# A change to a kernel

A Trainium2 kernel in raw Bass. Each change is traced through the code before it is run; then its result is given, and at the end why.

## The inputs

From the reference program:

~~~python
kernel_name = 'mk_flamingo_gated_d2_seqx_r8_74a391'
~~~

The reference program's inputs, by name, type and shape:

~~~text
x: float32 [8, 128, 128]
ctx_1024: float32 [8, 120, 128]
g_xattn: float32 [2]
g_ffn: float32 [2]
L0_xattn_ln_gamma: float32 [128]
L0_xattn_ln_beta: float32 [128]
L0_xattn_w_q: float32 [128, 1024]
L0_xattn_w_kv: float32 [128, 2048]
L0_xattn_w_out: float32 [1024, 128]
L0_xattn_b_out: float32 [128]
L0_xattn_gate: float32 [1]
L0_ffn_gate_w: float32 [128, 8]
L0_ffn_gate_b: float32 [8]
L0_ffn_w1: float32 [8, 128, 256]
L0_ffn_b1: float32 [8, 256]
L0_ffn_w2: float32 [8, 256, 128]
L0_ffn_b2: float32 [8, 128]
L1_xattn_Wq: float32 [128, 128]
L1_xattn_bq: float32 [128]
L1_xattn_Wk: float32 [128, 128]
L1_xattn_bk: float32 [128]
L1_xattn_Wv: float32 [128, 128]
L1_xattn_bv: float32 [128]
L1_ffn_Wr1: float32 [128, 32]
L1_ffn_br1: float32 [32]
L1_ffn_Wr2: float32 [32, 8]
L1_ffn_br2: float32 [8]
L1_ffn_Ws1: float32 [128, 512]
L1_ffn_bs1: float32 [512]
L1_ffn_Ws2: float32 [512, 128]
L1_ffn_bs2: float32 [128]
L1_ffn_We1: float32 [8, 128, 512]
L1_ffn_be1: float32 [8, 512]
L1_ffn_We2: float32 [8, 512, 128]
L1_ffn_be2: float32 [8, 128]
~~~

## The kernel

This version passes the check below. Parts that the changes do not touch are left out, as marked.

~~~python
import concourse.bass as bass
from concourse import mybir
from contextlib import ExitStack
F32 = mybir.dt.float32
F32R = mybir.dt.float32r
BF16 = mybir.dt.bfloat16
I32 = mybir.dt.int32
U32 = mybir.dt.uint32
ALU = mybir.AluOpType
ACT = mybir.ActivationFunctionType
AX = mybir.AxisListType.X
BANKS = 8
EPS = 1e-5
def flamingo_kernel(nc: bass.Bass, t, out: bass.AP):
    B, TOK, C = t["x"].shape
    SK = t["ctx_1024"].shape[1]
    INNER = t["L0_xattn_w_q"].shape[1]
    DH = 64
    H = INNER // DH
    CH = INNER // 128
    N = B * TOK
    HALF = N // 2
    HB = B // 2
    KHALF = HB * SK
    SCALE0 = float(DH) ** -0.5
    SCALE1 = float(C) ** -0.5
    E = t["L0_ffn_w1"].shape[0]
# ... lines 28 to 30 left out
    HC1 = HID1 // 128
    R1 = t["L1_ffn_Wr1"].shape[1]
    HG = 4
    GROUPS = H // HG
    STEPS = B * GROUPS
    TILES = 2 * HALF // 128 + E - 1
# ... lines 37 to 42 stand in the diff
    LT, LPV, LY = 3, 4, 7
    X0, X0N = "x", "x normed"
    schedule = []
# ... lines 46 to 71 stand in the diff
    unit_at = {unit: u for u, unit in enumerate(units)}
    chunks_of = {1: HC0, 3: HC1}
    def add_units(mine, between):
        rest = list(between)
# ... lines 76 to 120 left out
    def with_gaps(items, after):
        return [part for item in items for part in ([[item], []] if item[0] in after else [[item]])]
    rest = add_units(expert_units(1, 0)[n_tail:], one_by_one(
        [("stats", 1, 1), ("xhat", 1, 1), ("k1", 0), ("xT", 1, 1), ("logits", 1, 1), ("top", 1, 1), ("v1", 0),
         ("hot", 1, 1), ("weights", 1, 1), ("k1", 1), ("v1", 1), ("wT", 1, 1), ("b2", 1, 1)]))
    attend1 = {p: with_gaps(norm_items(2, p) + [("q1", p), ("s1", p), ("pT1", p), ("o1", p)], ("xhat", "s1"))
# ... lines 127 to 156 stand in the diff
    fill_at = {}
    fills_of_bank = [0] * BANKS
    def plan(key, bank):
        fill_at[key] = (bank, fills_of_bank[bank])
# ... lines 161 to 166 left out
    for item in schedule:
        if item[0] in FILLS and 0 <= step < STEPS + LY - 1:
# ... lines 169 to 171 left out
        elif item[0] in FILLS:
            plan(item, turn % 6)
            turn += 1
        elif item[0] in ("down", "dnt"):
# ... lines 176 to 188 left out
    with ExitStack() as ctx:
        def sb(name, shape, dt=F32):
            return ctx.enter_context(nc.sbuf_tensor(f"{name}_sb", shape, dt))
        def sem(name):
            return ctx.enter_context(nc.semaphore(name))
        bank = [ctx.enter_context(nc.psum_tensor(f"bank{i}", [128, 512], F32)) for i in range(BANKS)]
        bank_full = [sem(f"bank_full{i}") for i in range(BANKS)]
        bank_read = [sem(f"bank_read{i}") for i in range(BANKS)]
        def ps(key):
            return bank[fill_at[key][0]]
        def full(key):
            return bank_full[fill_at[key][0]]
        def read(key):
            return bank_read[fill_at[key][0]]
        def wait_full(eng, key):
            b, n = fill_at[key]
            eng.wait_ge(bank_full[b], n + 1)
        def wait_read(eng, key):
            b, n = fill_at[key]
            eng.wait_ge(bank_read[b], n + 1)
# ... lines 209 to 217 left out
        xhat = sb("xhat", [128, B, C])
        xnT = sb("xnT", [C, N])
# ... lines 220 to 229 left out
        b2_0 = sb("b2_0", [E, C])
        b2_1 = sb("b2_1", [E, C])
# ... lines 232 to 238 stand in the diff
        bv_row = sb("bv_row", [SK, C])
        bs2_row = sb("bs2_row", [128, C])
# ... lines 241 to 245 left out
        ident = sb("ident", [128, 128])
        iota_e = sb("iota_e", [128, E])
        minus_half = sb("minus_half", [128, B])
        stats = sb("stats", [128, B, 6])
# ... lines 250 to 252 left out
        logits = sb("logits", [128, B, E])
# ... lines 254 to 257 left out
        top = sb("top", [128, B, 8])
# ... lines 259 to 272 left out
        hot = sb("hot", [128, 2, B, E])
# ... lines 274 to 276 left out
        p0_ring = sb("p0", [128, 4, HG, SK])
        negmax = sb("negmax", [128, 2, HG])
        sum0 = sb("sum0", [128, 2, HG])
        recip0 = sb("recip0", [128, 2, HG])
        p0 = [p0_ring[:, (i + 2) % 4] for i in range(4)]
# ... lines 282 to 284 left out
        with ExitStack() as turn1:
            qT = sb1("qT", [128, CH, N])
# ... lines 287 to 290 left out
        tile_w1_0 = sb("tile_w1", [C, TILES, HID1])
        xs_0 = sb("xs_0", [128, TILES, C])
        be1 = sb("be1", [E, HID1])
        before_m = sb("before_m", [128, 128], BF16)
        ones_m = sb("ones_m", [128, 128], BF16)
# ... lines 296 to 304 stand in the diff
        slot_of = sb("slot_of", [128, HB, E])
# ... lines 306 to 311 stand in the diff
        tile_hot = sb("tile_hot", [E, TILES])
        bias_t = sb("bias_t", [128, 2, HC1, TILES])
        comb_w = sb("comb_w", [128, B, 2])
        hT = sb("hT", [128, 2, HC1, HALF])
# ... lines 316 to 319 left out
        pT1 = sb("pT1", [SK, B, 128])
# ... lines 321 to 331 left out
        xs_1 = w_kv[:, 0:TILES * C].rearrange("p (j c) -> p j c", c=C)
        x_rows = (xs_0[:], xs_1)
        y_of = [home.rearrange("p (k b c) -> p k b c", k=2, c=C)
                for home in (w_out[:].rearrange("p k c -> p (k c)"), w_q[:, :])]
# ... lines 336 to 342 stand in the diff
        split_turn = {0: 0, 1: 2, 3: 4}
        parts = {
# ... lines 345 to 351 left out
        for name in ("ctx_0", "ctx_1", "x", "w_v", "w_k", "w_q", "w_out", "cols", "w1", "w2", "we1", "we2", "wqkv1",
                     "router", "rows", "b_out", "gates", "be1", "xs_clear"):
            loaded[name] = sem(f"loaded_{name}")
        zeroed = sem("zeroed")
        ident_ready = sem("ident_ready")
        consts_ready = sem("consts_ready")
        exps0_ready = sem("exps0_ready")
        bias0_ready = sem("bias0_ready")
        recip_ready = sem("recip_ready")
        tanh_ready = sem("tanh_ready")
        dve_chain = sem("dve_chain")
        pool_chain = sem("pool_chain")
        var_ready = sem("var_ready")
        rstd_ready = sem("rstd_ready")
        xhat_ready = sem("xhat_ready")
        probs_ready = sem("probs_ready")
        probs1_ready = sem("probs1_ready")
        hi_ready = sem("hi_ready")
        lo_ready_dve = sem("lo_ready_dve")
        lo_ready_pool = sem("lo_ready_pool")
        x_split = sem("x_split")
        ctx_split = sem("ctx_split")
        x_ready = sem("x_ready")
        router_in = sem("router_in")
        router_exp = sem("router_exp")
        weights_ready = sem("weights_ready")
        stored = sem("stored")
        w1_landed = [sem(f"w1_landed{j}") for j in range(TILES)]
        xs_landed = [sem(f"xs_landed{g}") for g in range(TGROUPS)]
        ys_stored = [sem(f"ys_stored{p}") for p in range(2)]
# ... lines 382 to 392 stand in the diff
        def half_of(p):
            if isinstance(p, tuple):
                return slice(*p)
            return slice(HB * p, HB * (p + 1))
# ... lines 397 to 400 left out
        def wait_loaded(eng, name):
            eng.wait_ge(loaded[name], 16 * LOAD_COUNT.get(name, 1))
        row = lambda v: v.rearrange("(a n) -> a n", a=1)
        @block.sync
        def _(sp):
            def load(dst, src, name):
                sp.dma_start(dst, src).then_inc(loaded[name], 16)
# ... lines 408 to 413 left out
            sp.wait_ge(zeroed, 1)
# ... lines 415 to 419 left out
            load(col_rows[BK:BK + 1, :], row(t["L1_xattn_bk"]), "cols")
            load(col_rows[BR1:BR1 + 1, 0:R1], row(t["L1_ffn_br1"]), "cols")
            load(gates[:, 0:2], bcast_rows(t["g_xattn"], 128), "gates")
            load(gates[:, 2:4], bcast_rows(t["g_ffn"], 128), "gates")
            load(gates[:, 4:5], bcast_rows(t["L0_xattn_gate"], 128), "gates")
# ... lines 425 to 457 stand in the diff
                    wait_read(sp, ("dnt", p, js.stop - 1))
# ... lines 459 to 469 stand in the diff
                sp.wait_ge(x_ready, i + 1)
                sp.dma_start(out[i], x[:, i, :]).then_inc(stored, 16)
# ... lines 472 to 478 stand in the diff
                                    base=0, pattern=[[-1, 128]], channel_multiplier=1).then_inc(ident_ready, 1)
            nc.gpsimd.memset(minus_half[:], -0.5).then_inc(consts_ready, 1)
# ... lines 481 to 487 stand in the diff
                (bv_row[:], bcast_rows(t["L1_xattn_bv"], SK), "rows"),
                (bs2_row[:], bcast_rows(t["L1_ffn_bs2"], 128), "rows"),
# ... lines 490 to 501 left out
            for item in schedule:
# ... lines 503 to 513 left out
                elif item[0] == "attend" and 0 <= item[1] - 1 < STEPS:
                    j = item[1] - 1
                    pool.wait_ge(recip_ready, j + 1)
                    nc.gpsimd.tensor_tensor(p0[j % 4], p0[j % 4], recip0[:, j % 2, :].unsqueeze(2)
                                            .broadcast_to([128, HG, SK]), ALU.mult).then_inc(probs_ready, 1)
                    if 8 <= j < len(late) + 4:
                        load(*late[j - 4])
                elif item[0] == "consts":
# ... lines 522 to 526 left out
                    nc.gpsimd.affine_select(out=before_m[:], in_=ones_m[:], compare_op=ALU.is_gt, fill=0.0,
                                            base=0, pattern=[[1, 128]], channel_multiplier=-1) \
                        .then_inc(tables_ready, 1)
                    nc.gpsimd.affine_select(out=lower_e[:], in_=lowers[:], compare_op=ALU.is_gt, fill=0.0,
                                            base=0, pattern=[[1, E], [-1, E]], channel_multiplier=0) \
# ... lines 532 to 538 stand in the diff
                    _, p, i = item
                    if i == 0:
                        pool.wait_ge(slots_ready, p + 1)
                        pool.wait_ge(loaded["xs_clear"], 32)
                    for k in range(2):
                        pool.indirect_dma_start(
                            out=xs_hbm[p], out_offset=bass.IndirectOffsetOnAxis(
                                ap=slots[:, p, k, i:i + 1].bitcast(U32), axis=0),
# ... lines 547 to 559 stand in the diff
                    norms += 1
                    pool.wait_ge(var_ready, norms)
# ... lines 562 to 564 left out
        def _(act):
            def copy_out(key, dst, src):
                wait_full(act, key)
                nc.scalar.copy(dst, src).then_inc(read(key), 1)
            shifted = 0
            gates_done = False
            for item in schedule:
# ... lines 572 to 582 left out
                elif kind == "k0" and item[2] == 1:
                    if not gates_done:
                        gates_done = True
                        wait_loaded(act, "gates")
                        nc.scalar.activation(tanhs[:], gates[:], ACT.Tanh).then_inc(tanh_ready, 1)
# ... lines 588 to 594 stand in the diff
                    if 0 <= j < STEPS:
                        if j >= 4:
                            wait_full(act, ("o0", (j - 4) | 1))
                        copy_out(("pT0", j), pT0[j % 4],
                                 ps(("pT0", j))[0:SK, :].rearrange("p (h q) -> p h q", h=HG))
                    j = i - LPV
                    if 0 <= j < STEPS and j % 2:
                        b, half = j // GROUPS, (j % GROUPS) // 2
                        if b >= 2:
                            wait_full(act, ("y0", b - 2))
                        copy_out(("o0", j), oT[:, b % 2, half * CH // 2:(half + 1) * CH // 2, :],
# ... lines 606 to 612 stand in the diff
                        if i >= 4:
# ... lines 614 to 620 stand in the diff
                    shifted += 1
                    act.wait_ge(router_in, shifted)
                    nc.scalar.activation(probs[:, bs], logits[:, bs], ACT.Exp).then_inc(router_exp, 1)
                elif kind == "top" and item[1] == 3:
                    bs = half_of(item[2])
                    shifted += 1
                    act.wait_ge(router_in, shifted)
                    nc.scalar.activation(small[:, bs], small2[:, bs], ACT.Exp, scale=0.5).then_inc(router_exp, 1)
# ... lines 629 to 636 left out
                elif kind == "r1":
                    p = item[1]
                    wait_full(act, item)
                    nc.scalar.activation(r1T[:, HALF * p:HALF * (p + 1)], ps(item)[0:R1, :], ACT.Relu,
                                         bias=cols[0:R1, BR1:BR1 + 1]).then_inc(read(item), 1)
                elif kind == "up":
                    _, n, p, e, c = item
                    u = unit_at[(n, p, e)]
                    if u >= 2:
                        wait_full(act, ("down", *units[u - 2]))
# ... lines 647 to 651 left out
                    nc.scalar.activation(hT[:, u % 2, c, :], ps(item)[:, :], ACT.Relu if n == 1 else ACT.Silu,
                                         bias=cols[:, col:col + 1]).then_inc(read(item), 1)
                elif kind == "upt":
                    _, p, j = item
                    u = TILES * p + j
                    if u >= RING:
                        wait_full(act, ("dnt", (u - RING) // TILES, (u - RING) % TILES))
                    if j == 0:
                        wait_read(act, ("bias", p))
# ... lines 661 to 664 left out
                    last.then_inc(read(item), 1)
        @block.vector
        def _(dve):
            chain = [0]
            def link(ins):
                chain[0] += 1
                ins.then_inc(dve_chain, 1)
                dve.wait_ge(dve_chain, chain[0])
            def copy_out(key, dst, src):
                wait_full(dve, key)
                nc.vector.tensor_copy(dst, src).then_inc(read(key), 1)
# ... lines 676 to 681 stand in the diff
                    s = ps(key)[:, 0:HG * SK].rearrange("p (h k) -> p h k", h=HG)
# ... lines 683 to 693 stand in the diff
                                                .broadcast_to([128, HG, SK]), ALU.subtract).then_inc(read(key), 1)
                j = i - 1
# ... lines 696 to 705 left out
                if 0 <= j < STEPS and j % GROUPS == GROUPS - 1:
                    b = j // GROUPS
                    key = ("y0", b)
                    wait_full(dve, key)
                    nc.vector.scalar_tensor_tensor(out=x[:, b, :], in0=ps(key)[:, 0:C], scalar=gA[:, 0:1],
                                                   in1=x[:, b, :], op0=ALU.mult, op1=ALU.add) \
                        .then_inc(read(key), 1)
                    wait_read(dve, key)
# ... lines 714 to 718 left out
            for item in schedule:
# ... lines 720 to 735 left out
                elif kind == "cols":
                    copy_out(item, cols[:], ps(item)[:, 0:ROWS])
# ... lines 738 to 744 stand in the diff
                    bs = half_of(p)
                    for b in range(bs.start, bs.stop):
                        last = nc.vector.bn_stats(stats[:, b, :], src[:, b, :])
                    link(last)
# ... lines 749 to 751 left out
                    nc.vector.tensor_scalar(veps[:, bs], mv[:, bs, 1], EPS, None, ALU.add).then_inc(var_ready, 1)
                elif kind == "xhat":
# ... lines 754 to 760 left out
                    if n == X0:
                        link(last)
                    else:
                        last.then_inc(xhat_ready, 1)
                elif kind == "xT":
# ... lines 766 to 773 stand in the diff
                                                cols[:, BETA:BETA + 1], ALU.mult, ALU.add).then_inc(read(item), 1)
                    else:
                        nc.vector.tensor_copy(dst, ps(item)[:, :]).then_inc(read(item), 1)
# ... lines 777 to 780 left out
                elif kind == "xbias":
                    if item[1] == 0:
# ... lines 783 to 785 left out
                        bias, gate, bs = b_out_row, gA[:, 0:1], slice(0, B)
                    else:
                        wait_loaded(dve, "rows")
                        bias, gate, bs = bs2_row, tanhs[:, 3:4], half_of(item[2])
# ... lines 790 to 794 left out
                elif kind == "logits":
# ... lines 796 to 798 left out
                    bias = (gate_b_row if n == 1 else br2_row)[:].unsqueeze(1).broadcast_to([128, HB, E])
                    wait_full(dve, item)
                    nc.vector.tensor_tensor(logits[:, bs], lg, bias, ALU.add).then_inc(read(item), 1)
# ... lines 802 to 824 left out
                elif kind == "hot":
                    _, n, p = item
                    bs = half_of(p)
                    link(nc.vector.tensor_copy(top_atf[:, bs], top_at[:, bs]))
                    for k in range(2):
                        last = nc.vector.tensor_tensor(
                            hot[:, k, bs], top_atf[:, bs, k:k + 1].broadcast_to([128, HB, E]),
# ... lines 832 to 838 stand in the diff
                    _, n, p = item
                    bs = half_of(p)
# ... lines 841 to 849 left out
                    for k in range(2):
                        last = nc.vector.tensor_tensor(hotw[:, k], hot[:, k, bs],
                                                       tw[:, bs, k:k + 1].broadcast_to([128, HB, E]), ALU.mult)
                    link(last)
                    link(nc.vector.tensor_tensor(wts[:, bs], hotw[:, 0], hotw[:, 1], ALU.add))
                    nc.vector.tensor_scalar(wts[:, bs], wts[:, bs], gate, None, ALU.mult).then_inc(weights_ready, 1)
                    weight_sets += 1
# ... lines 857 to 893 stand in the diff
                elif kind == "gT":
                    _, p, g = item
                    js = group_tiles(g)
                    turn_g = TGROUPS * p + g
                    if turn_g >= 2:
                        q, h = divmod(turn_g - 2, TGROUPS)
                        wait_full(dve, ("upt", q, group_tiles(h).stop - 1))
# ... lines 901 to 904 left out
                elif kind == "comb":
                    p = item[1]
                    dve.wait_ge(gathered[p], 16 * 2 * HB)
# ... lines 908 to 920 left out
                elif kind == "b2":
                    xs = x[:, half_of(item[2]), :].rearrange("p b c -> p (b c)")
                    wait_full(dve, item)
                    nc.vector.tensor_tensor(xs, ps(item)[:, :], xs, ALU.add).then_inc(read(item), 1)
                    wait_read(dve, item)
                elif kind == "k1":
                    p = item[1]
                    wait_full(dve, item)
                    nc.vector.tensor_scalar(k1T[:, KHALF * p:KHALF * (p + 1)], ps(item)[:, 0:KHALF],
                                            cols[:, BK:BK + 1], None, ALU.add).then_inc(read(item), 1)
                elif kind == "v1":
                    wait_full(dve, item)
                    nc.vector.tensor_tensor(v1[:, half_of(item[1]), :],
                                            ps(item)[0:SK, :].rearrange("p (b c) -> p b c", c=C),
                                            bv_row[:].unsqueeze(1).broadcast_to([SK, HB, C]), ALU.add) \
                        .then_inc(read(item), 1)
                elif kind == "q1":
                    p = item[1]
                    wait_full(dve, item)
                    nc.vector.tensor_scalar(q1T[:, HALF * p:HALF * (p + 1)], ps(item)[:, :],
                                            cols[:, BQ:BQ + 1], None, ALU.add).then_inc(read(item), 1)
                elif kind == "s1":
# ... lines 943 to 946 left out
                    nc.vector.tensor_tensor(p1[:, bs, :], s, small[:, bs].unsqueeze(2)
                                            .broadcast_to([128, HB, SK]), ALU.subtract).then_inc(read(item), 1)
                elif kind == "o1":
# ... lines 950 to 959 left out
                    last.then_inc(read(item), 1)
# ... lines 961 to 971 left out
        def _(pe):
            def attend(i):
# ... lines 974 to 989 left out
                if 0 <= m < STEPS:
                    key = ("pT0", m)
# ... lines 992 to 995 left out
                    last.then_inc(full(key), 1)
                m = i - LPV
                if 0 <= m < STEPS and m % 2:
                    key = ("o0", m)
# ... lines 1000 to 1011 left out
                    last.then_inc(full(key), 1)
                m = i - LY
                if 0 <= m < STEPS and m % GROUPS == GROUPS - 1:
                    b = m // GROUPS
                    key = ("y0", b)
# ... lines 1017 to 1024 left out
                    last.then_inc(full(key), 1)
            seen = set()
            def first(name):
# ... lines 1028 to 1041 left out
            for item in schedule:
                kind = item[0]
                key = item
# ... lines 1045 to 1052 left out
                if kind == "ctxT":
                    first(f"ctx_{item[1]}")
                    for i in range(HB):
                        last = nc.tensor.transpose(dst[:, SK * i:SK * (i + 1)], ctx_tok[:, HB * item[1] + i, :],
# ... lines 1057 to 1063 stand in the diff
                    wait_read(pe, ("ctxT", b // HB))
                    if b < 2:
# ... lines 1066 to 1091 left out
                elif kind == "logits":
                    _, n, p = item
                    first("router")
                    wait_read(pe, ("xT", n, p) if n == 1 else ("r1", p))
# ... lines 1096 to 1106 left out
                elif kind == "b2":
                    _, n, p = item
                    wait_read(pe, ("wT", n, p))
# ... lines 1110 to 1124 left out
                elif kind == "q1":
                    p = item[1]
                    wait_read(pe, ("xT", 2, p))
                    last = nc.tensor.matmul(dst[:, :], wqkv1[:, 0, :], xnT[:, HALF * p:HALF * (p + 1)],
                                            start=True, stop=True)
                elif kind == "s1":
                    p = item[1]
                    wait_read(pe, ("q1", p))
# ... lines 1133 to 1143 left out
                elif kind == "o1":
                    p = item[1]
                    wait_read(pe, ("pT1", p))
# ... lines 1147 to 1151 left out
                elif kind == "r1":
                    p = item[1]
                    first("router")
                    wait_read(pe, ("xT", 3, p))
# ... lines 1156 to 1177 left out
                elif kind == "bias":
                    p = item[1]
                    first("be1")
                    pe.wait_ge(tile_hot_ready, p + 1)
                    for c in range(HC1):
                        last = nc.tensor.matmul(dst[:, TILES * c:TILES * (c + 1)], be1[:, 128 * c:128 * (c + 1)],
                                                tile_hot[:], start=True, stop=True)
                elif kind == "gT":
                    _, p, g = item
                    pe.wait_ge(xs_landed[g], 16 * (p + 1))
                    for i, j in enumerate(group_tiles(g)):
                        last = nc.tensor.transpose(dst[:, 128 * i:128 * (i + 1)], x_rows[p][:, j, :], ident[:])
                elif kind == "upt":
                    _, p, j = item
                    wait_read(pe, ("gT", p, j // TG))
                    pe.wait_ge(w1_landed[j], 16 * (p + 1))
                    at = xsT[:, (TGROUPS * p + j // TG) % 2, 128 * (j % TG):128 * (j % TG + 1)]
# ... lines 1195 to 1197 left out
                elif kind == "dnt":
# ... lines 1199 to 1201 left out
                    if j == 0:
                        pe.wait_ge(tile_e_ready, p + 1)
# ... lines 1204 to 1210 left out
                elif kind == "down":
# ... lines 1212 to 1215 left out
                    for c in range(chunks):
                        wait_read(pe, ("up", n, p, e, c))
# ... lines 1218 to 1240 left out
~~~

## The check

Each version is built for the chip and then run in the instruction-level simulator with its race detector on. The run must end, and the outputs must be finite and agree with the reference within bounds. A version can fail by a data race, a semaphore race, a deadlock, NaN or inf, wrong values, a read of memory that it has not written, or a refusal by the build. The simulator fills memory that was never written with NaN and refuses most reads of bytes that still belong to an earlier tile.

## Change 1, to the kernel above

~~~diff
--- before.py
+++ after.py
@@ -37,6 +37,7 @@
     TG = 4
     TGROUPS = -(-TILES // TG)
     SLOTS = TILES * 128
+    PAGES = HALF // 128
     RING = 3
     def group_tiles(g):
         return range(TG * g, min(TG * (g + 1), TILES))
@@ -46,26 +47,22 @@
     def expert_units(n, p):
         return [(n, p, e) for e in range(E)] if n == 1 else [(n, p, E)]
     def route_items(n, p):
-        head = [("logits", n, p), ("top", n, p), ("hot", n, p), ("weights", n, p)]
-        if n == 3:
-            head += [("rank", p), ("w1tiles", p), *(("scatter", p, i) for i in range(HB)), ("bias", p)]
-        return head + [("wT", n, p), ("b2", n, p)]
-    def tile_items(p, between, lag=2):
-        rest = list(between)
-        for j in range(TILES + lag):
-            if j < TILES:
-                if j == 0:
+        return [("logits", n, p), ("top", n, p), ("hot", n, p), ("weights", n, p), ("wT", n, p), ("b2", n, p)]
+    def tile_items(between, lag=2):
+        tiles = [(p, j) for p in range(2) for j in range(TILES)]
+        schedule.append(("gT", 0, 0))
+        for u in range(len(tiles) + lag):
+            if u < len(tiles):
+                p, j = tiles[u]
+                if j == 0 and p:
                     schedule.append(("gT", p, 0))
                 if j % TG == TG - 2 and j // TG + 1 < TGROUPS:
                     schedule.append(("gT", p, j // TG + 1))
                 schedule.append(("upt", p, j))
-            if rest:
-                schedule.extend(rest.pop(0))
-            if j >= lag:
-                schedule.append(("dnt", p, j - lag))
-            if rest:
-                schedule.extend(rest.pop(0))
-        return rest
+            schedule.extend(between.get((u, 0), []))
+            if u >= lag:
+                schedule.append(("dnt", *tiles[u - lag]))
+            schedule.extend(between.get((u, 1), []))
     def norm_items(n, p):
         return [("stats", n, p), ("xhat", n, p), ("xT", n, p)]
     units = expert_units(1, 0) + expert_units(1, 1) + expert_units(3, 0) + expert_units(3, 1)
@@ -127,30 +124,28 @@
                for p in range(2)}
     into_ff1 = {p: with_gaps(norm_items(3, p) + [("xbias", 3, p), ("r1", p), ("logits", 3, p), ("top", 3, p)],
                              ("xhat",)) for p in range(2)}
-    dispatch = {p: [[("hot", 3, p), ("weights", 3, p), ("rank", p), ("w1tiles", p)],
-                    [("scatter", p, i) for i in range(HB)] + [("bias", p), ("wT", 3, p)], [("b2", 3, p)]]
-                for p in range(2)}
     chain = [[]] + attend1[0] + into_ff1[0]
     chain = [(rest[k] if k < len(rest) else []) + items for k, items in enumerate(chain)]
     chain[2] = [("split", "we1", 0)] + chain[2]
     chain[0] = [("consts",)] + chain[0]
     rest = add_units(expert_units(1, 1), chain)
-    shared = expert_units(3, 0)[0]
     for items in rest:
         schedule.extend(items)
-    schedule.extend(("up", *shared, c) for c in range(HC1))
-    schedule.append(("down", *units[unit_at[shared] - 1]))
-    chain = [[]] + attend1[1] + into_ff1[1] + dispatch[1]
-    schedule.extend(dispatch[0][0])
-    schedule.extend(chain.pop(0) + chain.pop(0))
-    schedule.append(("down", *shared))
-    schedule.extend(dispatch[0][1] + dispatch[0][2] + chain.pop(0))
-    rest = tile_items(0, [items for item in chain for items in (item, [])])
-    rest = tile_items(1, rest + [[]] * 6 + [[("gather", 0), ("comb", 0)]])
-    shared = expert_units(3, 1)[0]
+    first, second = expert_units(3, 0)[0], expert_units(3, 1)[0]
+    scatters = {p: [("scatter", p, i) for i in range(HB)] for p in range(2)}
+    schedule += [("hot", 3, 0), ("up", *first, 0), ("up", *first, 1), ("rank", 0), ("down", *units[unit_at[first] - 1]),
+                 ("up", *first, 2), ("up", *first, 3), ("scatter", 0, 0), ("stats", 2, 1), *scatters[0][1:],
+                 ("tiles", 0), ("xhat", 2, 1), ("weights", 3, 0), ("down", *first), ("xT", 2, 1), ("bias", 0),
+                 ("q1", 1), ("wT", 3, 0), ("s1", 1), ("b2", 3, 0), ("yslots", 0), ("pT1", 1), ("o1", 1)]
+    chain = into_ff1[1] + [[("hot", 3, 1), ("rank", 1)], [*scatters[1], ("tiles", 1)], [("weights", 3, 1)],
+                           [("bias", 1), ("wT", 3, 1)], [("b2", 3, 1), ("yslots", 1)]]
+    between = {(k // 2, k % 2): items for k, items in enumerate(chain)}
+    between[TILES + 6, 0] = [("gather", 0)]
+    between[TILES + 12, 0] = [("comb", 0)]
+    tile_items(between)
     schedule.append(("gather", 1))
-    schedule.extend(("up", *shared, c) for c in range(HC1))
-    schedule.append(("down", *shared))
+    schedule.extend(("up", *second, c) for c in range(HC1))
+    schedule.append(("down", *second))
     schedule.append(("comb", 1))
     def by_scalar(item):
         return item[0] == "v0" or item[2] == 1 or (item[0] == "q0" and item[1] % 2 == 1)
@@ -232,7 +227,8 @@
         ROW_B1, ROW_BS1 = 0, E * HC0
         ROW_G = ROW_BS1 + HC1
         ROWS = ROW_G + 5
-        col_rows = sb("col_rows", [ROWS, 128])
+        col_rows_all = sb("col_rows", [128, 128])
+        col_rows, zero_rows = col_rows_all[0:ROWS], col_rows_all[64:128]
         cols = sb("cols", [128, ROWS])
         GAMMA, BETA, BQ, BK, BR1 = range(ROW_G, ROW_G + 5)
         b_out_row = sb("b_out_row", [128, C])
@@ -296,9 +292,9 @@
         lower_e = sb("lower_e", [128, E, E])
         iota_j = sb("iota_j", [128, TILES])
         iota_p = sb("iota_p", [128, 1])
-        filled = sb("filled", [128, TG])
+        filled = sb("filled", [128, PAGES])
         sel = sb("sel", [128, HB + 1, E], BF16)
-        more = sb("more", [128, E, TG])
+        more = sb("more", [128, E, PAGES])
         tiles_of = sb("tiles_of", [128, E])
         lowers = sb("lowers", [128, E, E])
         start_of = sb("start_of", [128, E])
@@ -306,6 +302,11 @@
         slot_k = sb("slot_k", [128, 2, HB, E])
         slot_f = sb("slot_f", [128, 2, HB])
         slots = sb("slots", [128, 2, 2, HB], I32)
+        y_slots = sb("y_slots", [128, 2, 2, HB], I32)
+        y_slot_of = sb("y_slot_of", [128, HB, E])
+        skipped = sb("skipped", [128, E])
+        page_of = sb("page_of", [128, 2, TILES], I32)
+        page_f = sb("page_f", [128, TILES])
         past = sb("past", [128, TILES, E])
         tile_ef = sb("tile_ef", [128, TILES])
         tile_e = sb("tile_e", [128, 2, TILES], I32)
@@ -336,7 +337,7 @@
         xsT = pT0_all[:].rearrange("p r h q -> p r (h q)")
         hT_t = p0_ring[:].rearrange("p r h k -> p (r h k)")[:, 0:RING * HC1 * 128] \
             .rearrange("p (r c q) -> p r c q", r=RING, q=128)
-        xs_hbm = [nc.dram_tensor(f"xs_hbm{p}", (SLOTS, C), F32).ap() for p in range(2)]
+        xs_hbm = [nc.dram_tensor(f"xs_hbm{p}", (E * HALF, C), F32).ap() for p in range(2)]
         ys_hbm = [nc.dram_tensor(f"ys_hbm{p}", (SLOTS, C), F32).ap() for p in range(2)]
         pT0_in_w_q = w_q[0:SK, :].rearrange("p (r h q) -> p r h q", r=2, q=128)
         pT0 = [pT0_own[:, 0], pT0_own[:, 1], pT0_in_w_q[:, 0], pT0_in_w_q[:, 1]]
@@ -382,11 +383,12 @@
         scattered = [sem(f"scattered{p}") for p in range(2)]
         gathered = [sem(f"gathered{p}") for p in range(2)]
         tables_ready = sem("tables_ready")
-        xs_zero = sem("xs_zero")
         sel_ready = sem("sel_ready")
         tile_e_ready = sem("tile_e_ready")
+        tile_e_map = sem("tile_e_map")
         tile_hot_ready = sem("tile_hot_ready")
         slots_ready = sem("slots_ready")
+        y_slots_ready = sem("y_slots_ready")
         def split_cols(name, i):
             width = HID0 if name == "w1" else 512
             return slice(width * i, width * (i + 1))
@@ -425,33 +427,40 @@
             load(b_out_row[:], bcast_rows(t["L0_xattn_b_out"], 128), "b_out")
             load(w_out[:], t["L0_xattn_w_out"].rearrange("(k p) c -> p k c", p=128), "w_out")
             load(w1[:], t["L0_ffn_w1"].rearrange("e c h -> c e h"), "w1")
-            sp.wait_ge(xs_zero, 1)
-            for p in range(2):
-                load(xs_hbm[p].rearrange("(j s) c -> s j c", s=128),
-                     xnT[:, 0:C].unsqueeze(1).broadcast_to([128, TILES, C]), "xs_clear")
             load(w2[:], t["L0_ffn_w2"].rearrange("e (k p) c -> p e k c", p=128), "w2")
             load(we2[:, 0:E], t["L1_ffn_We2"].rearrange("e (k p) c -> p e k c", p=128), "we2")
             load(we2[:, E], t["L1_ffn_Ws2"].rearrange("(k p) c -> p k c", p=128), "we2")
+            for p in range(2):
+                load(xs_hbm[p].rearrange("(j s) c -> s j c", s=64),
+                     zero_rows.unsqueeze(1).broadcast_to([64, E * HALF // 64, C]), "xs_clear")
             wait_full(sp, ("s0", STEPS - 1))
             wait_full(sp, ("o0", STEPS - 1))
             load(we1[:, 0, :], t["L1_ffn_Ws1"], "we1")
             load(be1[:], t["L1_ffn_be1"], "be1")
-            def load_w1_tiles(p):
-                sp.wait_ge(tile_e_ready, p + 1)
-                for j in range(TILES):
+            def load_w1(p, js):
+                for j in js:
                     e = sp.value_load(tile_e[0:1, p, j:j + 1], min_val=0, max_val=E - 1)
                     if p:
                         sp.wait_ge(w1_landed[j], 16)
                     sp.dma_start(w1_tile(p, j), t["L1_ffn_We1"][bass.ds(e, 1), :, :].rearrange("a c h -> (a c) h")) \
                         .then_inc(w1_landed[j], 16)
-            def load_xs(p):
+            def load_xs(p, g):
+                pages = xs_hbm[p].rearrange("(j s) c -> j s c", s=128)
+                for j in group_tiles(g):
+                    page = sp.value_load(page_of[0:1, p, j:j + 1], min_val=0, max_val=E * PAGES - 1)
+                    sp.dma_start(x_rows[p][:, j, :], pages[bass.ds(page, 1), :, :].rearrange("a s c -> (a s) c")) \
+                        .then_inc(xs_landed[g], 16)
+            def load_tiles(p):
+                sp.wait_ge(tile_e_ready, p + 1)
+                load_w1(p, range(0, 6))
                 sp.wait_ge(scattered[p], 16 * 2 * HB)
-                for g in range(TGROUPS):
-                    js = group_tiles(g)
-                    if p:
-                        sp.wait_ge(xs_landed[g], 16)
-                    sp.dma_start(x_rows[p][:, js.start:js.stop, :], xs_hbm[p][128 * js.start:128 * js.stop, :]
-                                 .rearrange("(j s) c -> s j c", s=128)).then_inc(xs_landed[g], 16)
+                if p:
+                    for g in range(TGROUPS):
+                        sp.wait_ge(xs_landed[g], 16 * len(group_tiles(g)))
+                load_xs(p, 0)
+                for g in range(1, TGROUPS):
+                    load_w1(p, range(3 * g + 3, 3 * g + 6))
+                    load_xs(p, g)
             def store_ys(p):
                 for g in range(TGROUPS):
                     js = group_tiles(g)
@@ -459,11 +468,9 @@
                     wait_read(sp, ("dnt", p, js.stop - 2))
                     sp.dma_start(ys_hbm[p][128 * js.start:128 * js.stop, :].rearrange("(j s) c -> s j c", s=128),
                                  x_rows[p][:, js.start:js.stop, :]).then_inc(ys_stored[p], 16)
-            load_w1_tiles(0)
-            load_xs(0)
+            load_tiles(0)
             wait_read(sp, ("down", 1, 1, E - 1))
-            load_w1_tiles(1)
-            load_xs(1)
+            load_tiles(1)
             store_ys(0)
             store_ys(1)
             for i in range(B):
@@ -472,7 +479,7 @@
             sp.wait_ge(stored, 16 * B)
         @block.gpsimd
         def _(pool):
-            nc.gpsimd.memset(col_rows[:], 0.0).then_inc(zeroed, 1)
+            nc.gpsimd.memset(col_rows_all[:], 0.0).then_inc(zeroed, 1)
             nc.gpsimd.memset(ident[:], 0.0).then_inc(pool_chain, 1)
             pool.wait_ge(pool_chain, 1)
             nc.gpsimd.affine_select(out=ident[:], in_=ident[:], compare_op=ALU.not_equal, fill=1.0,
@@ -481,7 +488,6 @@
             for e in range(E):
                 nc.gpsimd.memset(iota_e[:, e:e + 1], float(e)).then_inc(consts_ready, 1)
             pool.wait_ge(consts_ready, E + 1)
-            nc.gpsimd.memset(xnT[:, 0:C], 0.0).then_inc(xs_zero, 1)
             def load(dst, src, name):
                 pool.dma_start(dst, src).then_inc(loaded[name], 16)
             late = [
@@ -532,7 +538,7 @@
                         .then_inc(tables_ready, 1)
                     for j in range(TILES):
                         nc.gpsimd.memset(iota_j[:, j:j + 1], float(j)).then_inc(tables_ready, 1)
-                    for m in range(TG):
+                    for m in range(PAGES):
                         nc.gpsimd.memset(filled[:, m:m + 1], 128.0 * m).then_inc(tables_ready, 1)
                     nc.gpsimd.memset(sel[:, HB, :], 0.0).then_inc(tables_ready, 1)
                 elif item[0] == "scatter":
@@ -547,13 +553,14 @@
                             in_=xhat[:, HB * p + i, :], in_offset=None).then_inc(scattered[p], 16)
                 elif item[0] == "gather":
                     p = item[1]
+                    pool.wait_ge(y_slots_ready, p + 1)
                     pool.wait_ge(ys_stored[p], 16 * TGROUPS)
                     for i in range(HB):
                         for k in range(2):
                             pool.indirect_dma_start(
                                 out=y_of[p][:, k, i, :], out_offset=None, in_=ys_hbm[p],
                                 in_offset=bass.IndirectOffsetOnAxis(
-                                    ap=slots[:, p, k, i:i + 1].bitcast(U32), axis=0)).then_inc(gathered[p], 16)
+                                    ap=y_slots[:, p, k, i:i + 1].bitcast(U32), axis=0)).then_inc(gathered[p], 16)
                 elif item[0] == "stats":
                     p = item[2]
                     bs = half_of(p)
@@ -588,7 +595,8 @@
                     copy_out(item, kT[:, item[1], KHALF:2 * KHALF], ps(item)[:, 0:KHALF])
                 elif kind == "q0" and by_scalar(item):
                     _, c, p = item
-                    copy_out(item, qT[:, c, HALF * p:HALF * (p + 1)], ps(item)[:, :])
+                    wait_full(act, item)
+                    nc.scalar.mul(qT[:, c, HALF * p:HALF * (p + 1)], ps(item)[:, :], SCALE0).then_inc(read(item), 1)
                 elif kind == "attend":
                     i = item[1]
                     j = i - LT
@@ -606,7 +614,7 @@
                                  ps(("o0", j))[:, :].rearrange("p (c q) -> p c q", q=128))
                     if i < STEPS and i % 2 == 0:
                         wait_read(act, ("s0", i))
-                        nc.scalar.activation(p0[i % 4], p0[i % 4], ACT.Exp, scale=SCALE0) \
+                        nc.scalar.activation(p0[i % 4], p0[i % 4], ACT.Exp) \
                             .then_inc(exps0_ready, 1)
                     elif i < STEPS:
                         act.wait_ge(bias0_ready, i // 2 + 1)
@@ -614,7 +622,7 @@
                             wait_full(act, ("pT0", i - 4))
                         for h in range(HG):
                             last = nc.scalar.activation(p0[i % 4][:, h, :], ps(("s0", i))[:, SK * h:SK * (h + 1)],
-                                                        ACT.Exp, bias=negmax[:, 1, h:h + 1], scale=SCALE0)
+                                                        ACT.Exp, bias=negmax[:, 1, h:h + 1])
                         last.then_inc(read(("s0", i)), 1)
                 elif kind == "logits":
                     bs = half_of(item[2])
@@ -676,6 +684,12 @@
             def split_two(raw, hi, lo, signal):
                 link(nc.vector.tensor_copy(hi, raw))
                 nc.vector.tensor_tensor(lo, raw, hi.bitcast(F32), ALU.subtract).then_inc(signal, 1)
+            def pick_slots(p, of, dst, signal):
+                for k in range(2):
+                    last = nc.vector.tensor_tensor(slot_k[:, k], hot[:, k, half_of(p)], of[:], ALU.mult)
+                link(last)
+                link(nc.vector.tensor_reduce(slot_f[:], slot_k[:], AX, ALU.add))
+                nc.vector.tensor_copy(dst, slot_f[:]).then_inc(signal, 1)
             def attend(i):
                 if i < STEPS:
                     key = ("s0", i)
@@ -683,11 +697,10 @@
                     wait_full(dve, key)
                     if i % 2 and i >= 2:
                         wait_read(dve, ("s0", i - 2))
-                    link(nc.vector.tensor_reduce(negmax[:, i % 2, :], s, AX, ALU.max))
                     if i % 2:
-                        nc.vector.tensor_scalar(negmax[:, 1, :], negmax[:, 1, :], -SCALE0, None, ALU.mult) \
-                            .then_inc(bias0_ready, 1)
+                        nc.vector.tensor_reduce(negmax[:, 1, :], s, AX, ALU.max, negate=True).then_inc(bias0_ready, 1)
                     else:
+                        link(nc.vector.tensor_reduce(negmax[:, 0, :], s, AX, ALU.max))
                         if i >= 4:
                             wait_full(dve, ("pT0", i - 4))
                         nc.vector.tensor_tensor(p0[i % 4], s, negmax[:, 0, :].unsqueeze(2)
@@ -738,7 +751,9 @@
                 elif kind == "k0" and item[2] == 0:
                     copy_out(item, kT[:, item[1], 0:KHALF], ps(item)[:, 0:KHALF])
                 elif kind == "q0" and not by_scalar(item):
-                    copy_out(item, qT[:, item[1], 0:HALF], ps(item)[:, :])
+                    wait_full(dve, item)
+                    nc.vector.tensor_scalar(qT[:, item[1], 0:HALF], ps(item)[:, :], SCALE0, None, ALU.mult) \
+                        .then_inc(read(item), 1)
                 elif kind == "stats":
                     _, n, p = item
                     src = xhat if n == X0N else x
@@ -766,8 +781,6 @@
                     _, n, p = item
                     dst = xnT[:, HALF * p:HALF * (p + 1)]
                     wait_full(dve, item)
-                    if (n, p) == (0, 0):
-                        wait_loaded(dve, "xs_clear")
                     if n == 0:
                         wait_read(dve, ("cols",))
                         nc.vector.tensor_scalar(dst, ps(item)[:, :], cols[:, GAMMA:GAMMA + 1],
@@ -832,7 +845,7 @@
                             iota_e[:].unsqueeze(1).broadcast_to([128, HB, E]), ALU.is_equal)
                     link(last)
                     if n == 3:
-                        dve.wait_ge(tables_ready, 2 + TILES + TG + 1)
+                        dve.wait_ge(tables_ready, 2 + TILES + PAGES + 1)
                         nc.vector.tensor_tensor(sel[:, 0:HB, :], hot[:, 0, bs], hot[:, 1, bs], ALU.add) \
                             .then_inc(sel_ready, 1)
                 elif kind == "weights":
@@ -857,37 +870,47 @@
                     dve.wait_ge(weights_ready, weight_sets)
                 elif kind == "rank":
                     p = item[1]
-                    bs = half_of(p)
-                    ranks = ps(item)[:, 0:HB * E].rearrange("p (b e) -> p b e", e=E)
-                    totals = ps(item)[:, HB * E:(HB + 1) * E]
                     wait_full(dve, item)
-                    link(nc.vector.tensor_tensor(more[:], totals.unsqueeze(2).broadcast_to([128, E, TG]),
-                                                 filled[:].unsqueeze(1).broadcast_to([128, E, TG]), ALU.is_gt))
+                    link(nc.vector.scalar_tensor_tensor(
+                        out=slot_of[:], in0=iota_e[:].unsqueeze(1).broadcast_to([128, HB, E]), scalar=float(HALF),
+                        in1=ps(item)[:, 0:HB * E].rearrange("p (b e) -> p b e", e=E), op0=ALU.mult, op1=ALU.add))
+                    pick_slots(p, slot_of, slots[:, p], slots_ready)
+                elif kind == "tiles":
+                    p = item[1]
+                    key = ("rank", p)
+                    ranks = ps(key)[:, 0:HB * E].rearrange("p (b e) -> p b e", e=E)
+                    totals = ps(key)[:, HB * E:(HB + 1) * E]
+                    link(nc.vector.tensor_tensor(more[:], totals.unsqueeze(2).broadcast_to([128, E, PAGES]),
+                                                 filled[:].unsqueeze(1).broadcast_to([128, E, PAGES]), ALU.is_gt))
                     link(nc.vector.tensor_reduce(tiles_of[:], more[:], AX, ALU.add))
                     link(nc.vector.tensor_tensor(lowers[:], tiles_of[:].unsqueeze(1).broadcast_to([128, E, E]),
                                                  lower_e[:], ALU.mult))
                     link(nc.vector.tensor_reduce(start_of[:], lowers[:], AX, ALU.add))
                     nc.vector.scalar_tensor_tensor(
-                        out=slot_of[:], in0=start_of[:].unsqueeze(1).broadcast_to([128, HB, E]), scalar=128.0,
-                        in1=ranks, op0=ALU.mult, op1=ALU.add).then_inc(read(item), 1)
+                        out=y_slot_of[:], in0=start_of[:].unsqueeze(1).broadcast_to([128, HB, E]), scalar=128.0,
+                        in1=ranks, op0=ALU.mult, op1=ALU.add).then_inc(read(key), 1)
                     link(nc.vector.tensor_tensor(
                         past[:, :, 1:E], start_of[:, 1:E].unsqueeze(1).broadcast_to([128, TILES, E - 1]),
                         iota_j[:].unsqueeze(2).broadcast_to([128, TILES, E - 1]), ALU.is_le))
                     link(nc.vector.tensor_reduce(tile_ef[:], past[:, :, 1:E], AX, ALU.add))
-                    nc.vector.tensor_copy(tile_e[:, p, :], tile_ef[:]).then_inc(tile_e_ready, 1)
-                    wait_read(dve, item)
-                    for k in range(2):
-                        last = nc.vector.tensor_tensor(slot_k[:, k], hot[:, k, bs], slot_of[:], ALU.mult)
-                    link(last)
-                    for k in range(2):
-                        last = nc.vector.tensor_reduce(slot_f[:, k], slot_k[:, k], AX, ALU.add)
-                    link(last)
-                    nc.vector.tensor_copy(slots[:, p], slot_f[:]).then_inc(slots_ready, 1)
+                    nc.vector.tensor_copy(tile_e[:, p, :], tile_ef[:]).then_inc(tile_e_map, 1)
+                    link(nc.vector.tensor_scalar(skipped[:], tiles_of[:], -1.0, float(PAGES), ALU.mult, ALU.add))
+                    link(nc.vector.tensor_tensor(
+                        past[:, :, 1:E], past[:, :, 1:E],
+                        skipped[:, 0:E - 1].unsqueeze(1).broadcast_to([128, TILES, E - 1]), ALU.mult))
+                    link(nc.vector.tensor_reduce(page_f[:], past[:, :, 1:E], AX, ALU.add))
+                    link(nc.vector.tensor_tensor(page_f[:], page_f[:], iota_j[:], ALU.add))
+                    dve.wait_ge(tile_e_map, p + 1)
+                    nc.vector.tensor_scalar(page_of[:, p, :], page_f[:], float(E * PAGES - 1), None, ALU.min) \
+                        .then_inc(tile_e_ready, 1)
                     if p == 0:
                         link(nc.vector.tensor_tensor(lowers[:, 0, :], ident[:, 0:E], iota_e[:], ALU.mult))
                         link(nc.vector.tensor_reduce(iota_p[:], lowers[:, 0, :], AX, ALU.add))
                     nc.vector.tensor_scalar(tile_hot[:], tile_ef[0:E, :], iota_p[0:E, 0:1], None, ALU.is_equal) \
                         .then_inc(tile_hot_ready, 1)
+                    wait_read(dve, key)
+                elif kind == "yslots":
+                    pick_slots(item[1], y_slot_of, y_slots[:, item[1]], y_slots_ready)
                 elif kind == "bias":
                     p = item[1]
                     copy_out(item, bias_t[:, p].rearrange("p c j -> p (c j)"), ps(item)[:, 0:HC1 * TILES])
@@ -1057,7 +1080,7 @@
                                                    ident[0:SK, 0:SK])
                 elif kind == "cols":
                     first("cols")
-                    last = nc.tensor.transpose(dst[:, 0:ROWS], col_rows[:], ident[0:ROWS, 0:ROWS])
+                    last = nc.tensor.transpose(dst[:, 0:ROWS], col_rows, ident[0:ROWS, 0:ROWS])
                 elif kind == "v0":
                     _, b, p = item
                     first("w_v")
~~~

### Trace

1. The hunks in diff order.
   - `PAGES = HALF // 128`.
   - `route_items`, `tile_items` and the tail of the schedule are rewritten. New kinds are `tiles` and `yslots`. Both halves' tiles run in one stream.
   - `col_rows_all` has 128 partitions, and `zero_rows` is partitions 64 to 127.
   - `filled` and `more` are sized by PAGES. New tensors are `y_slots`, `y_slot_of`, `skipped`, `page_of`, `page_f`.
   - `xs_hbm` grows to E*HALF rows.
   - `xs_zero` is removed. `tile_e_map` and `y_slots_ready` are added.
   - SP: the clear comes from `zero_rows`; `load_w1` and `load_tiles` are new and `load_xs` is rewritten, with one DMA per tile on `xs_landed[g]`.
   - Pool: `gather` uses `y_slots`.
   - ACT and DVE: SCALE0 moves into q0, and the max is negated in the reduce.
   - DVE: `rank` is split into `rank`, `tiles`, `yslots`.
   - PE: `cols` takes `col_rows` as an access pattern.

2. Sizes. A full-bank read `ps(item)[:, :]` into a HALF-wide slice gives HALF = 512, so N = 1024, B = 8, HB = 4. `range(3 * g + 3, 3 * g + 6)` for g = 1..3 covers 6..14, which with 0..5 matches TILES = 8 + E - 1 = 15 at E = 8. TG = 4, TGROUPS = 4, PAGES = 4. `("up", *first, 3)` gives HC1 = 4. Groups hold 4, 4, 4, 3 tiles.

3. Is `zero_rows` truly zero? ROWS = 8*HC0 + 4 + 5. `hT` holds HC1 = 4 chunks, so HC0 is at most 4 and ROWS at most 41, below 64. The memset covers 128 partitions and SP waits `zeroed` before these loads. The destination is [64, 64, 128], equal to 4096 rows. The scatter waits 32 on `xs_clear`, which is both loads. The removed `xnT` source takes its WAR wait with it, and nothing else read those zeros.

4. Is the softmax consistent? q0 is scaled on ACT for odd c or p = 1, and on DVE otherwise: every q0 is covered once. Exp then needs no scale, and the negated max is the bias. `negmax[:, 1]` is rewritten only after `wait_read(dve, ("s0", i - 2))`. ACT waits `bias0_ready` at i // 2 + 1, and there is one increment per odd i. Ordered.

5. Page arithmetic. The scatter row is 512*e + rank, with rank at most 511, so below 4096. Tile j of expert e gets the sum over e' < e of (4 - tiles_e') plus j, which is 4e + (j - start_e). That is the right page. For spare tiles it is clipped to 31, which fits `max_val` 31. Those tiles read zeros or finite rows and are never gathered. `page_f`, `past` and `skipped` are linked on each producer. `tile_e_map` is waited before `page_of` is signalled on `tile_e_ready`, so SP sees both tables.

6. Does the rank bank stay held? `("rank", p)` is released by the `y_slot_of` instruction in `tiles`. For p = 0 the round-robin fills in between are ups 2 and 3; for p = 1 at most one tile step intervenes. The bank comes round after six fills, so no cycle forms. `slot_of` is linked. `y_slot_of` is covered by `wait_read(dve, key)` at the end of `tiles`, before `yslots`. `tiles` for p = 1 comes after `yslots` 0, so the value survives.

7. Moved items. `scatter` 0 reads xhat of half 0 while `xhat` 2,1 writes half 1. Pool meets scatter (0, 0), then `stats` 2,1; DVE does `rank` 0 before that stats, so no cycle. The hand-written list holds all of attention's second half. `xT` 2,1 rewrites the second half of `xnT` after the last `(1, 1)` down has been drained. The outer name `first` is shadowed by PE's own `def first(name)` only inside that engine's function.

8. The merged stream. At u = 15 the order is gT (1,0), upt (1,0), dnt (0,13). ACT's ring of three waits for dnt u - 3, which was scheduled in step u - 1. No deadlock appears.

9. Counts on `xs_landed`. Before, there was one DMA per group and half: 16, then 32. Now `for j in group_tiles(g): ... .then_inc(xs_landed[g], 16)` gives four DMAs: 64 after half 0 for g = 0..2, and 48 for g = 3. Half 1 takes them to 128 and 96. SP's own wait follows the change: `sp.wait_ge(xs_landed[g], 16 * len(group_tiles(g)))`. Does PE's wait follow too? It is printed in the kernel and no hunk touches it: `pe.wait_ge(xs_landed[g], 16 * (p + 1))`.

10. First trip, p = 0, g = 0: PE waits for 16, while four DMAs of 16 increments each can be in flight. The Trainium skill's page on DMA states that two DMAs in flight sharing a semaphore can fill each other's count, because each engine's completion counts one. It also says that DMAs on one queue are not completed in FIFO order. So 16 may be met by a mixture of tiles 0..3, and even tile 0 may be incomplete. Then `for i, j in enumerate(group_tiles(g))` transposes `x_rows[0][:, j, :]` for all four, three of which the wait cannot cover by any reading.

11. Could another wait close it? Before gT (0,0), PE waits on banks and on `tile_e_ready`/`tile_hot_ready` items, which come before SP even issues these loads. The `w1_landed[j]` wait comes in `upt`, after gT, and concerns other DMAs. Nothing orders the landings before the transposes.

12. Second half: p = 1, g = 0 waits for 32, already exceeded by half 0's 64. PE may transpose `x_rows[1]` before any of its loads is issued. The middle group g = 2 and the last g = 3 (48 against 32) have the same defect.

13. Ranking. The fault holds on every schedule as an ordering fault. It has two faces: a wait for 16 of 64 that different unordered increments can meet, and the unordered read of `x_rows`. PE meets the wait before it performs the read. The passing code takes care to wait for 16 before issuing the second half's increments, which fits a detector that watches such sharing. The forecast is a semaphore race on `xs_landed[0]`, with the data race on `x_rows` as the near alternative.

Verdict before the run: it fails with a semaphore race (chance of passing: 3 in 100).

### Result

The version failed with a semaphore race.

~~~text
SemaphoreRace: PE (I-4596) waits for semaphore $174 xs_landed0 >= 16, which can be met by SP (I-180) (incremented it to 16) and also by SP (I-222) (incremented it to 64): on hardware the wait may pass after either.
~~~

## Trying a fix

Steps 9 and 10 found it: `xs_landed0` is `xs_landed[0]`, PE's wait in `gT` still asks for 16, and the per-tile loads of `load_xs` take it to 64. The wait has to ask for 16 per tile of the group and half, `16 * len(group_tiles(g)) * (p + 1)`.

~~~diff
--- before.py
+++ after.py
@@ -1208,5 +1208,5 @@
                 elif kind == "gT":
                     _, p, g = item
-                    pe.wait_ge(xs_landed[g], 16 * (p + 1))
+                    pe.wait_ge(xs_landed[g], 16 * len(group_tiles(g)) * (p + 1))
                     for i, j in enumerate(group_tiles(g)):
                         last = nc.tensor.transpose(dst[:, 128 * i:128 * (i + 1)], x_rows[p][:, j, :], ident[:])
~~~

PE now waits for 64 and 128 on the groups of four tiles and 48 and 96 on the last, the full totals of the loads issued by then. SP waits for the first half's total before it issues the second half's loads, so they cannot fill PE's first count. No new wait cycle appears. The remaining risk is a second fault that the early stop hid, in the moved items, reused buffers or left-out lines. Chance of passing: 77 in 100.

The patched version passed the check.

The pass confirms that PE's group wait was the fault and that the race detector finds no second one behind it; the patched version was not run on a chip. It cures the fault, since the count is now met only by the whole group. It gives up no part of the change: transposes wait for a whole group, as they did with one DMA per group. A semaphore per tile, like `w1_landed[j]`, would also serve.

## Why change 1 failed

The rule is in the message: a wait for at least a count must not be open to different increments. Among DMA increments on one semaphore, one left out of the count is safe only when it is ordered after the wait or after the increments counted. SP issues a group's loads without waiting between them, so neither order held.

Before the change, each group and half had one DMA, and SP waited for the first half's before issuing the second's.

A chip would be harmed too: the Trainium skill's page on DMA says that DMAs in flight on a shared semaphore can fill each other's count, so the transposes could read stale rows.

The trace in hindsight. Step 9 decided it, by setting the new totals against PE's unchanged wait. Step 11 is false where it says that before gT (0,0) PE waits on `tile_e_ready`, and that these waits "come before SP even issues these loads". The `tile_e_ready` wait stands in `dnt` at `j == 0`, after that gT. `tile_hot_ready`, waited in `bias`, has no order with SP's loads, since SP waits for `tile_e_ready` and `scattered`. Its conclusion still holds, as neither wait covers a landing. The second-half fault of step 12 was not shown by a run of its own; the patched version's count for that half covers it. The bank rotation in step 6 leans on partly left-out planning lines, and the patched version's pass settles that doubt and those of steps 3 to 8 for the simulator.

To carry over. When one DMA is split into several on the same semaphore, recount every wait on it on every engine, and for every later round that builds on the total.
